# A change to a kernel

A Trainium2 kernel in raw Bass. Each change is traced through the code before it is run; then its result is given, and at the end why.

## The inputs

From the reference program:

~~~python
kernel_name = 'mk_hybrid_d2_jaxref_r8_174a96'
~~~

The reference program's inputs, by name, type and shape:

~~~text
L0_attn_a_x: float32 [2, 1024, 128]
L0_attn_a_Wq: float32 [1024, 128]
L0_attn_a_Wk: float32 [256, 128]
L0_attn_a_Wv: float32 [256, 128]
L0_attn_a_Wo: float32 [128, 1024]
L0_attn_a_qA: float32 [8, 128]
L0_attn_a_qB: float32 [1024, 8]
L0_attn_a_kA: float32 [8, 128]
L0_attn_a_kB: float32 [256, 8]
L0_attn_a_vA: float32 [8, 128]
L0_attn_a_vB: float32 [256, 8]
L0_attn_a_oA: float32 [8, 1024]
L0_attn_a_oB: float32 [128, 8]
L0_attn_b_Wq: float32 [128, 128]
L0_attn_b_bq: float32 [128]
L0_attn_b_Wk: float32 [128, 128]
L0_attn_b_bk: float32 [128]
L0_attn_b_Wv: float32 [128, 128]
L0_attn_b_bv: float32 [128]
L0_attn_b_Wo: float32 [128, 128]
L0_attn_b_bo: float32 [128]
L0_ffn_gate_query: float32 [16, 128]
L0_ffn_log_temp: float32 []
L0_ffn_w1: float32 [16, 128, 512]
L0_ffn_b1: float32 [16, 512]
L0_ffn_w2: float32 [16, 512, 128]
L0_ffn_b2: float32 [16, 128]
L1_attn_a_Wq: float32 [128, 128]
L1_attn_a_Wk: float32 [128, 128]
L1_attn_a_Wv: float32 [128, 128]
L1_attn_a_Wo: float32 [128, 128]
L1_attn_b_time_decay: float32 [128]
L1_attn_b_time_first: float32 [128]
L1_attn_b_time_mix_k: float32 [1, 1, 128]
L1_attn_b_time_mix_v: float32 [1, 1, 128]
L1_attn_b_time_mix_r: float32 [1, 1, 128]
L1_attn_b_W_key: float32 [128, 128]
L1_attn_b_W_value: float32 [128, 128]
L1_attn_b_W_receptance: float32 [128, 128]
L1_attn_b_W_output: float32 [128, 128]
L1_ffn_ln1_w: float32 [128]
L1_ffn_c_attn_w: float32 [128, 384]
L1_ffn_c_proj_w: float32 [128, 128]
L1_ffn_ln2_w: float32 [128]
L1_ffn_router_w: float32 [128, 8]
L1_ffn_w1: float32 [128, 2048]
L1_ffn_w2: float32 [2048, 128]
~~~

## The kernel

This version passes the check below. Parts that the changes do not touch are left out, as marked.

~~~python
from contextlib import ExitStack, contextmanager
import concourse.bass as bass
from concourse import mybir
import numpy as np
F32 = mybir.dt.float32
U32 = mybir.dt.uint32
BF16 = mybir.dt.bfloat16
F32R = mybir.dt.float32r
ALU = mybir.AluOpType
ACT = mybir.ActivationFunctionType
AX = mybir.AxisListType.X
P = 128
B, T = 2, 1024
NT = T // P
TT = B * NT
N = B * T
HALF = 512
MASKED = -1.0e30
NQ, NKV, HD, RANK = 16, 4, 64, 8
REP = NQ // NKV
LORA_SCALE = 16 / RANK
NH, HD8 = 16, 8
# ... lines 23 to 27 left out
class Stage:
    def __init__(self, nc, ctx):
        self.nc, self.ctx = nc, ctx
        self.pool = [ctx.enter_context(nc.semaphore(f"stage_sem{n}")) for n in range(26)]
        self.names = {}
    def sb(self, name, shape, dt=F32):
        self.names[name] = self.names.get(name, 0) + 1
        if self.names[name] > 1:
            name = f"{name}_{self.names[name]}"
        return self.ctx.enter_context(self.nc.sbuf_tensor(name, shape, dt))
@contextmanager
def phase(S, n_sems):
    sems = S.pool[:n_sems]
    with S.nc.Block() as block:
        yield block, sems
    nums = [s.num for s in sems]
    S.nc.multi_engine_barrier(list(S.nc.engines), sems_to_clear=range(min(nums), max(nums) + 1))
class Chain:
    def __init__(self, eng, sem):
        self.eng, self.sem, self.n = eng, sem, 0
# ... lines 48 to 53 left out
    def link(self, ins):
        self.mark(ins)
        self.wait()
def load(S, pairs):
    with phase(S, 1) as (block, (landed,)):
        @block.sync
        def _(sp):
            for dst, src in pairs:
                sp.dma_start(dst, src).then_inc(landed, 16)
            sp.wait_ge(landed, 16 * len(pairs))
def layer_norm(S, src, wcol=None):
# ... lines 65 to 90 left out
        def _(act):
            act.wait_ge(var_ready, 1)
            act.activation(S.rstd[:], S.rstd[:], ACT.Sqrt).then_inc(std_ready, 1)
            for g in range(TT // 4):
                act.wait_ge(tp_ready, g + 1)
                act.activation(S.XTf[:, g * HALF:(g + 1) * HALF], S.PS[:, g % 2, :], ACT.Copy,
                               scale=1.0 if wcol is None else wcol).then_inc(tp_read, 1)
class Unit:
    def __init__(self, chains, dst, bias=None, add_scale=None, rows=P, func=None, scale=None,
                 row_bias=None):
        self.chains, self.dst, self.bias, self.add_scale, self.rows = chains, dst, bias, add_scale, rows
        self.func, self.scale, self.row_bias = func, scale, row_bias
def products(S, units):
    on_dve = [u.add_scale is not None or u.row_bias is not None or (n % 2 == 0 and u.func is None) for n, u in enumerate(units)]
    before = [sum(on_dve[:n + 1]) for n in range(len(units))]
    def used(u):
        return max(sl.stop for sl, _ in u.chains)
# ... lines 108 to 148 left out
def channel_units(S, w, dst, src=None, bias=None, func=None, scale=None):
# ... lines 150 to 152 left out
def token_units(S, w, dst, src=None, add_scale=None, bias=None):
    src = S.XTf if src is None else src
    units = []
# ... lines 156 to 160 left out
def units_of(nk):
    out = []
    for side in range(2):
        js = range(4 * side, 4 * side + 4)
        for kt in range(nk(js[-1])):
            out.append((side, kt, P * next(n for n, j in enumerate(js) if nk(j) > kt)))
    return out
# ... lines 168 to 171 left out
def schedule(nh, nk, lead, group, row_sums, after):
    units, groups = units_of(nk), row_groups(nk)
    L = max(len(units), 5)
    behind = (2 * L + 4 if len(groups) < NT else L + L // 2 + 1) if lead else 0
    at = [[] for _ in range(nh * L + behind + 12)]
# ... lines 177 to 187 left out
        for u, (side, kt, c0) in enumerate(units):
# ... lines 189 to 197 left out
def attention(S, F, nh, nk, tri, use_max):
    units, groups = units_of(nk), row_groups(nk)
    nu, nr, lead, PS = len(units), len(groups), use_max, S.PS
    at = schedule(nh, nk, lead, F.group, F.row_sums, F.after)
    BUFS, BUFP = 4, S.Pt.shape[1]
    with phase(S, 26) as (block, sems):
        (v_step, rows_ready, max_done, split_done, c_split, c_turned, c_copied, cols_ready, exp_done, hi_act, hi_dve,
         lo_pool, lo_dve, pv_done, div_step, divided, row_summed, spread_done) = sems[:18]
        loaded, c_loaded = sems[18:22], sems[22:26]
# ... lines 207 to 233 left out
        def c_psum(h):
            return rows_bank(("turn", h, 0), 64)[0:F.parts_rows, :].bitcast(BF16)
# ... lines 236 to 261 left out
        def _(pool):
            def values(h):
                if h < F.n_values:
                    if h >= F.v_bufs:
                        pool.wait_ge(pv_done, (h - F.v_bufs + 1) * nu)
                    F.prepare_v(pool, h, v_step)
            values(0)
            values(1)
            for events in at:
                for what, h, i in events:
                    U = h * nu + i
# ... lines 273 to 277 left out
        def _(pe):
# ... lines 279 to 292 left out
            for events in at:
                for what, h, i in events:
# ... lines 295 to 314 left out
                    elif what == "cols":
                        side, kt, c0 = units[i]
                        U = h * nu + i
# ... lines 318 to 329 left out
                        bank = PS[:, banks[U % len(banks)], :]
                        ins = F.cols_mm(pe, h, kt, bank[:, c0:HALF], side * HALF + c0, (side + 1) * HALF, hid is None)
                        if hid is not None:
                            ins = pe.matmul(bank[:, hid[0]], S.ident_b[:], hid[1], start=False, stop=True,
                                            skip_group_check=True)
# ... lines 335 to 338 left out
                    elif what == "values_hi":
                        side, kt, c0 = units[i]
                        U = h * nu + i
# ... lines 342 to 346 left out
                        if whole(U):
                            pe.wait_ge(exp_done, U + 1)
                            pe.matmul(out, F.v_tile(h, kt).bitcast(F32), S.Pt[:, U % BUFP, c0:HALF], start=start,
                                      stop=(h + 1) % F.group == 0 and kt == nk(4 * side + 3) - 1,
                                      skip_group_check=True).then_inc(pv_done, 1)
                        else:
                            hi_made(pe, U)
                            pe.matmul(out, F.v_tile(h, kt), S.Ph[:, U % BUFP, c0:HALF], start=start, stop=False,
                                      skip_group_check=True)
                    elif what == "values_lo" and not whole(h * nu + i):
                        side, kt, c0 = units[i]
                        U = h * nu + i
                        lo_made(pe, U)
                        pe.matmul(PS[0:F.m, 6 + side, c0:HALF], F.v_tile(h, kt), S.Pl[:, U % BUFP, c0:HALF],
                                  start=False, stop=(h + 1) % F.group == 0 and kt == nk(4 * side + 3) - 1,
                                  skip_group_check=True).then_inc(pv_done, 1)
        @block.vector
        def _(dve):
            own = Chain(dve, split_done)
# ... lines 366 to 373 left out
            for events in at:
                for what, h, i in events:
# ... lines 376 to 395 left out
                    elif what == "split":
                        U, c0 = h * nu + i, units[i][2]
                        if maker(U, F.hi_every, "act") == "dve":
                            dve.wait_ge(exp_done, U + 1)
                            if U >= BUFP:
                                dve.wait_ge(pv_done, U - BUFP + 1)
                            dve.tensor_copy(S.Ph[:, U % BUFP, c0:HALF], S.Pt[:, U % BUFP, c0:HALF]).then_inc(hi_dve, 1)
                        if maker(U, F.lo_every, "pool") == "dve":
                            lo_part(dve, U, c0, lo_dve)
                    elif what == "divide":
                        dve.wait_ge(pv_done, h * nu + last_unit(units, i) + 1)
# ... lines 407 to 412 left out
        def _(act):
            for events in at:
                for what, h, i in events:
                    if what == "cols":
                        side, kt, c0 = units[i]
                        U = h * nu + i
                        act.wait_ge(cols_ready, U + 1)
                        if U >= BUFP:
                            act.wait_ge(pv_done, U - BUFP + 1)
                        b, bank = U % BUFP, PS[:, banks[U % len(banks)], c0:HALF]
                        if maker(U, F.hi_every, "act") == "act":
                            act.activation(S.Ph[:, b, c0:HALF], bank, ACT.Exp).then_inc(hi_act, 1)
                        act.activation(S.Pt[:, b, c0:HALF], bank, ACT.Exp).then_inc(exp_done, 1)
                    elif what == "row_sum":
                        j = groups[i][0]
                        act.wait_ge(max_done, h * nr + i + 1)
                        if i == 0 and h >= 2:
                            act.wait_ge(c_turned, h - 1)
                        if h or i:
# ... lines 432 to 516 stand in the diff
                    xb = chunks[n][0]
# ... lines 518 to 541 stand in the diff
    group, n_load, n_values, v_bufs, v_steps, m = 1, 0, 1, 1, 2, P
    row_sums, parts_rows, n_c = True, 6 * NT, 2
    whole_every, hi_every, lo_every = 0, 4, 3
    after = 3, 4, 1
    def __init__(self, S, Kh, Kl, V, OT):
        self.S, self.Kh, self.Kl, self.V, self.OT = S, Kh, Kl, V, OT
    def rows_mm(self, pe, h, j, out, c0, c1, stop):
        q = self.S.Qw[:, h, j * P:(j + 1) * P]
        b = h // REP
        pe.matmul(out, q, self.Kh[:, b, c0:c1], start=True, stop=False, skip_group_check=True)
        return pe.matmul(out, q, self.Kl[:, b, c0:c1], start=False, stop=stop, skip_group_check=True)
    def cols_mm(self, pe, h, kt, out, q0, q1, stop):
        q, b = self.S.Qw[:, h, q0:q1], h // REP
        pe.matmul(out, self.Kh[:, b, kt * P:(kt + 1) * P], q, start=True, stop=False, skip_group_check=True)
        pe.matmul(out, self.Kl[:, b, kt * P:(kt + 1) * P], q, start=False, stop=False, skip_group_check=True)
        return pe.matmul(out, self.S.ones_b[:], self.S.crow[:, h % 4, q0:q1], start=False, stop=stop, skip_group_check=True)
    def c_rows(self, h):
        return [self.S.crow[0:3, h % 4, :], self.S.irow[0:3, h % 4, :]]
    def prepare_v(self, pool, h, step):
        hi, lo, v = self.S.Vm[:, :, :, 0:HD], self.S.Vm[:, :, :, HD:P], self.V[:, :, :, 0:HD]
        pool.tensor_copy(hi, v).then_inc(step, 1)
        pool.wait_ge(step, 1)
        pool.tensor_tensor(lo, v, hi.bitcast(F32), ALU.subtract).then_inc(step, 1)
    def v_tile(self, h, kt):
        return self.S.Vm[:, h // REP, kt, :]
    def spread(self, pe, h, side, out):
        return pe.matmul(out, self.S.ones_b[:], self.S.irow[:, h % 4, side * HALF:(side + 1) * HALF], start=True, stop=True)
    def divide(self, dve, h, side, step, divided, inv):
        S, n, ch = self.S, 2 * h + side, slice(HD * (h % 2), HD * (h % 2 + 1))
        bank, o = S.PS[:, 6 + side, :], S.Ou[ch, side, :]
        dve.tensor_copy(o, bank[HD:P, :]).then_inc(step, 1)
        dve.wait_ge(step, 2 * n + 1)
        dve.tensor_tensor(o, bank[0:HD, :], o, ALU.add).then_inc(step, 1)
        dve.wait_ge(step, 2 * n + 2)
        dve.tensor_tensor(self.OT[ch, h // REP, h % REP // 2, side * HALF:(side + 1) * HALF], o, inv[ch, :], ALU.mult).then_inc(divided, 1)
def attention_l0a(S, D):
    with ExitStack() as ctx:
        outer, S.ctx = S.ctx, ctx
        V = S.sb("l0a_v", [P, B, NT, P])
        Kh, Kl = S.sb("l0a_kh", [P, B, T], F32R), S.sb("l0a_kl", [P, B, T], F32R)
        S.Qw = S.sb("l0a_qw", [P, B * REP, T], F32R)
        S.crow, S.irow = S.sb("l0a_crow", [P, 4, T], BF16), S.sb("l0a_irow", [P, 4, T], BF16)
        S.Vm, S.Ou = S.sb("l0a_vm", [P, B, NT, P], F32R), S.sb("l0a_ou", [P, 2, HALF])
        S.idle = S.sb("l0a_idle", [P, T], BF16)
# ... lines 586 to 588 left out
        OT = S.sb("l0a_ot", [P, B, 2, T])
# ... lines 590 to 593 left out
            def _(pool):
                pool.memset(S.crow[:], 0.0)
                pool.memset(S.irow[:], 0.0)
        with S.nc.Fori(0, NKV) as g:
# ... lines 598 to 604 left out
            with ExitStack() as S.ctx:
# ... lines 606 to 608 left out
                for b in range(B):
                    heads = [(slice(HD * (h % 2), HD * (h % 2 + 1)), S.Qw[0:HD, REP * b + h, :], S.Qw[HD:P, REP * b + h, :])
# ... lines 611 to 615 left out
            Vf, units = V.rearrange("p b t c -> p (b t) c"), []
# ... lines 617 to 624 left out
            units = []
# ... lines 626 to 632 left out
        S.ctx = outer
def rope_project(S, x, jobs, cosT, sinT, t_cos, t_sin, t_sum, t_hi):
    units = [(job, n) for job in jobs for n in range(T // HALF)]
    with phase(S, 6) as (block, (bank_ready, bank_read, summed, hi_done, lo_done, copied)):
        @block.tensor
        def _(pe):
            for u, ((b, w, ws, scale, targets), n) in enumerate(units):
                if u >= 2:
                    pe.wait_ge(bank_read, 2 * (u - 1))
                xn = x[:, b, n * HALF:(n + 1) * HALF]
                pe.matmul(S.PS[:, 2 * (u % 2), :], w, xn, start=True, stop=True)
                pe.matmul(S.PS[:, 2 * (u % 2) + 1, :], ws, xn, start=True, stop=True).then_inc(bank_ready, 1)
        @block.vector
        def _(dve):
# ... lines 647 to 653 left out
            for u, ((b, w, ws, scale, targets), n) in enumerate(units):
                t0 = n * HALF
# ... lines 656 to 666 left out
        def _(pool):
            for u, ((b, w, ws, scale, targets), n) in enumerate(units):
                pool.wait_ge(bank_read, 2 * (u + 1))
                if u >= 2:
                    pool.wait_ge(lo_done, u - 1)
                    pool.wait_ge(copied, u - 1)
                pool.tensor_tensor(t_sum[:, u % 2, :], t_cos[:, u % 2, :], t_sin[:, u % 2, :], ALU.add).then_inc(summed, 1)
        @block.scalar
        def _(act):
            for u, ((b, w, ws, scale, targets), n) in enumerate(units):
                act.wait_ge(summed, u + 1)
                act.activation(t_hi[:, u % 2, :], t_sum[:, u % 2, :], ACT.Copy, scale=scale).then_inc(hi_done, 1)
                for ch, hi, lo in targets:
                    ins = act.activation(hi[:, n * HALF:(n + 1) * HALF], t_sum[ch, u % 2, :], ACT.Copy, scale=scale)
                ins.then_inc(copied, 1)
def moe_l0(S, D):
    with ExitStack() as ctx:
        outer, S.ctx = S.ctx, ctx
        tA, dA = S.sb("snk_t", [P, NT, B * E0]), S.sb("snk_d", [P, NT, B * E0])
        R = B * E0
# ... lines 687 to 691 left out
        diag = S.sb("diag_tmp", [P, 2, P])
# ... lines 693 to 705 left out
        PS = S.PS
# ... lines 707 to 841 left out
        with phase(S, 4) as (block, (h_ready, gelu_done, eo_ready, eo_read)):
# ... lines 843 to 876 left out
            def _(pool):
                for s in range(NS - POOL_SLOTS, NS):
                    pool.tensor_scalar(OHT[:, s, :], S.iota[:], idxc[:, s:s + 1], gc[:, s:s + 1],
                                       ALU.is_equal, ALU.mult)
            @block.vector
            def _(dve):
                for q in range(4):
                    for s in range(q * (NS - POOL_SLOTS) // 4, (q + 1) * (NS - POOL_SLOTS) // 4):
                        dve.tensor_scalar(OHT[:, s, :], S.iota[:], idxc[:, s:s + 1], gc[:, s:s + 1],
                                          ALU.is_equal, ALU.mult)
                    dve.wait_ge(eo_ready, 4 * (q + 1))
                    for b in range(B):
                        dve.tensor_tensor(EO[:, b, q, :], PS[:, 2 + 2 * (q % 2) + b, 0:P], b2[:, q, :],
                                          ALU.add).then_inc(eo_read, 1)
        units = []
        for b in range(B):
            for t4 in range(NT // 4):
                chains = [(slice(k * P, (k + 1) * P),
                           [(OHT[:, b * 4 + q, (4 * t4 + k) * P:(4 * t4 + k + 1) * P], EO[:, b, q, :]) for q in range(4)])
                          for k in range(4)]
                t0 = b * NT + 4 * t4
                units.append(Unit(chains, S.X[:, t0:t0 + 4, :].rearrange("p t c -> p (t c)"), add_scale=1.0))
        products(S, units)
        S.ctx = outer
# ... lines 901 to 907 stand in the diff
            norm, half_bo = S.sb("l0b_norm", [P, 4, NT, NH]), S.sb("l0b_half_bo", [P, P])
            products(S, token_units(S, w["q"], QKt[:, 0], bias=bias[:, 0, :]) + token_units(S, w["k"], QKt[:, 1], bias=bias[:, 1, :])
                     + token_units(S, w["v"], V.rearrange("p (t c) -> p t c", c=P), bias=bias[:, 2, :]))
            chunks = [(QKt[:, i, NT * b:NT * (b + 1), :], (Q, K)[i][:, b * T:(b + 1) * T]) for i in range(2) for b in range(B)]
            with phase(S, 9) as (block, (squared, summed, rooted, inverse, done, divided, turned, copied, halved)):
                @block.scalar
                def _(act):
                    for c, (x, out) in enumerate(chunks):
                        act.activation(sq[:, c], x, ACT.Square).then_inc(squared, 1)
                    for c in range(4):
                        act.wait_ge(summed, c + 1)
                        act.activation(norm[:, c], norm[:, c], ACT.Sqrt).then_inc(rooted, 1)
                    for c, (x, out) in enumerate(chunks):
                        act.wait_ge(turned, c + 1)
                        banks = S.PS[:, 2 * (c % 2):2 * (c % 2) + 2, :].rearrange("p a c -> p (a c)")
                        act.activation(out, banks, ACT.Copy).then_inc(copied, 1)
                @block.vector
                def _(dve):
                    ch = Chain(dve, done)
                    def total(c):
                        dve.wait_ge(squared, c + 1)
                        dve.tensor_reduce(norm[:, c], sq[:, c].rearrange("p t (h e) -> p t h e", e=HD8), AX,
                                          ALU.add).then_inc(summed, 1)
                    total(0)
                    for c, (x, out) in enumerate(chunks):
# ... lines 933 to 937 left out
                        heads = x.rearrange("p t (h e) -> p t h e", e=HD8)
                        dve.scalar_tensor_tensor(heads, heads, L0B_SCALE if c < B else 1.0,
                                                 norm[:, c].unsqueeze(3).to_broadcast([P, NT, NH, HD8]), ALU.mult,
                                                 ALU.mult).then_inc(divided, 1)
                @block.tensor
                def _(pe):
                    for c, (x, out) in enumerate(chunks):
                        pe.wait_ge(divided, c + 1)
                        if c >= 2:
                            pe.wait_ge(copied, c - 1)
                        for t in range(NT):
                            m = pe.transpose(S.PS[:, 2 * (c % 2) + t // 4, t % 4 * P:(t % 4 + 1) * P], x[:, t, :], S.ident[:])
                        m.then_inc(turned, 1)
                @block.gpsimd
                def _(pool):
                    pool.tensor_scalar(half_bo[:], bias[:, 3, :], 0.5, None, ALU.mult).then_inc(halved, 1)
# ... lines 954 to 970 stand in the diff
    with ExitStack() as ctx:
        outer, S.ctx = S.ctx, ctx
        Y = S.sb("l1f_y", [P, TT, P])
        with phase(S, 1) as (block, (copied,)):
            @block.vector
            def _(dve):
                dve.tensor_copy(Y[:], S.XN[:]).then_inc(copied, 1)
# ... lines 978 to 988 stand in the diff
        moe_l1(S, D, Y)
        with phase(S, 1) as (block, (added,)):
            @block.vector
            def _(dve):
                dve.tensor_tensor(S.X[:], S.X[:], Y[:], ALU.add).then_inc(added, 1)
        S.ctx = outer
def moe_l1(S, D, Y):
    lo, ex = S.sb("rt_l", [P, TT, E1]), S.sb("rt_e", [P, TT, E1])
    mx, sm = S.sb("rt_m", [P, TT]), S.sb("rt_s", [P, TT])
    t8, i8, if8 = S.sb("rt_t8", [P, TT, 8]), S.sb("rt_i8", [P, TT, 8], U32), S.sb("rt_f8", [P, TT, 8])
    gate, g2 = S.sb("rt_g", [P, TT, E1]), S.sb("rt_g2", [P, TT, E1])
    H = S.sb("l1f_h", [P, 4, N])
    W1, W2 = S.sb("l1f_w1", [P, 2, 2 * F1]), S.sb("l1f_w2", [P, 2, 4, P])
    PS = S.PS
    def load_pair(sp, i, pair, landed):
        sp.dma_start(W1[:, i, :], D["l1f_w1"][pair]).then_inc(landed, 16)
        sp.dma_start(W2[:, i, :, :], D["l1f_w2"][pair].rearrange("(f p) c -> p f c", p=P)).then_inc(landed, 16)
    with phase(S, 5) as (block, (routed, shifted, exped, done, first)):
        @block.sync
        def _(sp):
            load_pair(sp, 0, 0, first)
            sp.wait_ge(first, 32)
        psr = PS[:, 0, 0:TT * E1].rearrange("p (t e) -> p t e", e=E1)
        @block.tensor
        def _(pe):
            for t in range(TT):
                m = pe.matmul(psr[:, t, :], S.XTf[:, t * P:(t + 1) * P], S.w["router"], start=True, stop=True)
            m.then_inc(routed, 1)
        @block.scalar
        def _(act):
            act.wait_ge(shifted, 1)
            act.activation(ex[:], lo[:], ACT.Exp).then_inc(exped, 1)
        @block.vector
        def _(dve):
            ch = Chain(dve, done)
            def wide(x):
# ... lines 1025 to 1050 left out
            def _(sp):
                load_pair(sp, 1, body * 2 + 1, landed)
                sp.wait_ge(y_ready, 8)
                load_pair(sp, 0, body * 2 + 2, following)
                sp.wait_ge(landed, 32)
                sp.wait_ge(following, 32)
# ... lines 1057 to 1079 left out
            def _(act):
                for u in range(32):
                    f, n = divmod(u % 16, 4)
                    act.wait_ge(h_ready, u + 1)
                    if u == 16:
                        act.wait_ge(y_ready, 8)
                    act.activation(H[:, f, n * HALF:(n + 1) * HALF], PS[:, u % 4, :], ACT.Gelu).then_inc(gelu_done, 1)
# ... lines 1087 to 1098 left out
def rwkv(S, D):
    with ExitStack() as ctx:
        outer, S.ctx = S.ctx, ctx
# ... lines 1102 to 1104 left out
        K, V, R = (S.sb(f"rw_{x}", [P, N]) for x in "kvr")
# ... lines 1106 to 1121 left out
            def _(act):
                act.activation(wdec[:], S.tdecay[:], ACT.Exp).then_inc(to_act, 1)
# ... lines 1124 to 1126 left out
            def _(act):
                for i in range(3):
                    act.activation(split_b(mixes[i]), Xs[:, :, 1:T1], ACT.Copy, scale=S.tmix[:, i:i + 1]).then_inc(scaled, 1)
            @block.vector
            def _(dve):
                for i in range(3):
                    dve.wait_ge(scaled, i + 1)
                    out = split_b(mixes[i])
                    dve.scalar_tensor_tensor(out, Xs[:, :, 0:T], om[:, i:i + 1], out, ALU.mult, ALU.add)
        products(S, [unit for name, dst, src in (("k", K, mix), ("v", V, A), ("r", R, Bc))
                     for unit in channel_units(S, S.w["rwkv"][name], dst, src=src, func=ACT.Sigmoid if name == "r" else None)])
# ... lines 1138 to 1191 left out
        S.ctx = outer
SQUARES = ["l0b_q", "l0b_k", "l0b_v", "l0b_o", "l1a_q", "l1a_k", "l1a_v", "l1a_o", "c_proj",
           "rw_k", "rw_v", "rw_r", "rw_o"]
PACKED = [(n, P) for n in SQUARES + ["ident", "hidden", "hidden_t", "group", "ones"]] + [
# ... lines 1196 to 1199 left out
        S = Stage(nc, ctx)
        S.X, S.XN = S.sb("x_res", [P, TT, P]), S.sb("x_norm", [P, TT, P])
        S.XTf = S.sb("x_norm_t", [P, N])
        S.stats, S.mv, S.rstd = S.sb("ln_stats", [P, TT, 6]), S.sb("ln_mv", [P, TT, 2]), S.sb("ln_rstd", [P, TT])
        S.PS = ctx.enter_context(nc.psum_tensor("psum_banks", [P, 8, HALF], F32))
        packed, c0, at = S.sb("packed", [P, sum(w for _, w in PACKED)]), 0, {}
        for name, w in PACKED:
            at[name], c0 = packed[:, c0:c0 + w], c0 + w
        S.ident, S.group, S.ones, S.iota, S.tokid = (at[x] for x in ("ident", "group", "ones", "iota", "tokid"))
        S.ln1, S.ln2, S.tmix, S.tdecay, S.tfirst = (at[x] for x in ("ln1", "ln2", "tmix", "tdecay", "tfirst"))
        S.gq = at["gq"]
        S.rowmask = S.sb("rowmask", [P, 4, 96])
        S.ident_b, S.ones_b, S.tri_q = (S.sb(x, [P, P], BF16) for x in ("ident_b", "ones_b", "tri_q"))
        S.tri_k = S.sb("tri_k", [P, HALF], BF16)
        S.w = {"L0_attn_b": {x: at[f"l0b_{x}"] for x in "qkvo"}, "L1_attn_a": {x: at[f"l1a_{x}"] for x in "qkvo"},
               "c_attn": at["c_attn"], "c_proj": at["c_proj"], "router": at["router"],
               "rwkv": {x: at[f"rw_{x}"] for x in "kvro"}}
        S.b_rows = S.sb("b_rows", [P, 4, P])
        S.ltemp = S.sb("ltemp", [P, 1])
        S.nmax, S.cs, S.ct = S.sb("neg_max", [P, 2, NT]), S.sb("c_split", [P, 2, 6, NT], BF16), S.sb("c_turned", [6 * NT, 2, P], BF16)
        S.rsum = S.sb("row_sums", [P, 2, NT])
        S.q_parts, S.k_parts = (nc.dram_tensor(n, (NH, 3, HD8, B, T), BF16).ap() for n in ("q_parts", "k_parts"))
# ... lines 1222 to 1227 left out
            def _(dve):
                dve.memset(S.ones_b[:], 1.0)
                dve.tensor_copy(S.ident_b[:], S.ident[:])
                dve.tensor_copy(S.tri_q[:], at["hidden"])
                dve.tensor_copy(S.tri_k.rearrange("p (r q) -> p r q", q=P), at["hidden_t"].unsqueeze(1).to_broadcast([P, 4, P]))
# ... lines 1233 to 1238 left out
            def _(sp):
                sp.dma_start(out.rearrange("(t p) c -> p t c", p=P), S.X[:]).then_inc(stored, 16)
                sp.wait_ge(stored, 16)
# ... lines 1242 to 1247 left out
    cols = []
    for g in range(NKV):
        q, k, v = [], [], []
        for pair in range(2):
# ... lines 1252 to 1254 left out
        for order in (half, swap):
# ... lines 1256 to 1290 left out
    inv = (f(1) / np.power(f(10000.0), np.arange(0, HD, 2, dtype=f) / f(HD))).astype(f)
# ... lines 1292 to 1307 left out
~~~

## The check

Each version is built for the chip and then run in the instruction-level simulator with its race detector on. The run must end, and the outputs must be finite and agree with the reference within bounds. A version can fail by a data race, a semaphore race, a deadlock, NaN or inf, wrong values, a read of memory that it has not written, or a refusal by the build. The simulator fills memory that was never written with NaN and refuses most reads of bytes that still belong to an earlier tile.

## Change 1, to the kernel above

~~~diff
--- before.py
+++ after.py
@@ -432,85 +432,284 @@
                             act.wait_ge(row_summed, h * nr + i)
                         act.activation(S.idle[:], rows_bank(("rows", h, i), T), ACT.Exp, bias=S.nmax[:, h % 2, j:j + 1],
                                        accum_out=S.rsum[:, h % 2, j:j + 1]).then_inc(row_summed, 1)
+PBUFS, LAG = 4, 2
+def row_jobs(nk):
+    if nk(NT - 1) == 1:
+        return [("window", (i,), 0) for i in range(4)]
+    wide = [("wide", (i,), j) for j in (7, 6, 5, 4) for i in range(4)]
+    small = [("two", (a, a + 1), j) for j in (3, 2) for a in (0, 2)] + [("four", (0, 1, 2, 3), j) for j in (1, 0)]
+    out = []
+    for n, job in enumerate(wide):
+        out.append(job)
+        if n % 3 == 1 and small:
+            out.append(small.pop(0))
+    return out + small
+def side_jobs(ng, nu, nk, use_max, lead):
+    steps = [[] for _ in range(ng * nu + LAG + 5)]
+    if use_max:
+        per, last = row_jobs(nk), max(1, nu - 3)
+        for g in range(ng):
+            if g < lead:
+                steps[0] += [("rows", g, job) for job in per] + [("turn", g, 0)]
+            else:
+                s0 = 1 + (g - lead) * nu
+                for n, job in enumerate(per):
+                    steps[s0 + n * last // len(per)].append(("rows", g, job))
+                steps[s0 + last].append(("turn", g, 0))
+    units = units_of(nk)
+    for g in range(ng):
+        for side in range(2):
+            steps[1 + g * nu + last_unit(units, side) + LAG + 2].append(("divide", g, side))
+    return steps
+def four_heads(S, AO, nk, tri, use_max, SLOTS):
+    units, PS, nu, ng = units_of(nk), S.PS, len(units_of(nk)), B * NH // 4
+    lead = 0 if not use_max else 2 if nu < 4 else 1
+    steps = side_jobs(ng, nu, nk, use_max, lead)
+    order = [e for events in steps for e in events]
+    number = {e: n for n, e in enumerate(order)}
+    last_rows = {g: max((n for n, e in enumerate(order) if e[0] == "rows" and e[1] == g), default=-1) for g in range(ng)}
+    hpe, base, width = (1, 4, 2 * HALF) if use_max else (2, 2, HALF)
+    K = 75 if use_max else 72
+    total = ng * nu
+    def masked_units(U):
+        return sum(meets(units[V % nu]) for V in range(U + 1))
+    def meets(unit):
+        side, kt, _ = unit
+        return tri == "window" or 4 * side <= kt < 4 * side + 4
+    with phase(S, 19) as (block, sems):
+        (cols_ready, exp_done, masked, pv_done, evicted, job_ready, job_read, split_done, c_split, c_copied,
+         summed) = sems[:11]
+        loaded, c_loaded = sems[11:15], sems[15:19]
+        def pair(e, w):
+            m = number[e] % 2
+            return PS.rearrange("p a c -> p (a c)")[:, m * width:m * width + w]
+        def c_psum(g):
+            return pair(("turn", g, 0), 64)[0:96, :].bitcast(BF16)
+        def slot(g, i):
+            return 4 * (g % SLOTS) + i
+        @block.sync
+        def _(sp):
+            def load_group(g):
+                if g >= SLOTS:
+                    sp.wait_ge(cols_ready, (g - SLOTS + 1) * nu * 4 // hpe)
+                b, h0 = divmod(4 * g, NH)
+                for i in range(4):
+                    for part in range(3):
+                        sp.dma_start(S.Qst[24 * part:24 * (part + 1), slot(g, i), :],
+                                     S.q_parts[h0 + i, part, :, b, :].unsqueeze(0).to_broadcast([3, HD8, T])).then_inc(loaded[g % SLOTS], 16)
+                    sp.dma_start(S.Kst[0:72, slot(g, i), :],
+                                 S.k_parts[h0 + i, :, :, b, :].rearrange("j r t -> (j r) t").unsqueeze(0).to_broadcast([3, 24, T])).then_inc(loaded[g % SLOTS], 16)
+            def load_c(g):
+                sp.wait_ge(c_copied, g + 1)
+                for part in range(3):
+                    sp.dma_start(S.Qst[72 + part:73 + part, slot(g, 0):slot(g, 0) + 4, :],
+                                 S.ct[32 * part:32 * (part + 1), g % 2, :]).then_inc(c_loaded[g % SLOTS], 16)
+            for g in range(min(SLOTS, ng)):
+                load_group(g)
+            for g in range(ng):
+                if use_max:
+                    if g == 0:
+                        for early in range(lead):
+                            load_c(early)
+                    if g + lead < ng:
+                        load_c(g + lead)
+                if g + SLOTS < ng:
+                    load_group(g + SLOTS)
+        @block.tensor
+        def _(pe):
+            def cols(U, i):
+                (g, u), n = divmod(U, nu), (4 * U + i) // hpe
+                side, kt, c0 = units[u]
+                if i == 0 and u == 0:
+                    pe.wait_ge(loaded[g % SLOTS], 256 * (g // SLOTS + 1))
+                    if use_max:
+                        pe.wait_ge(c_loaded[g % SLOTS], 48 * (g // SLOTS + 1))
+                if i % hpe == 0 and n >= 2:
+                    pe.wait_ge(exp_done, n - 1)
+                m = pe.matmul(PS[:, base + n % 2 * hpe + i % hpe, c0:HALF], S.Kst[0:K, slot(g, i), kt * P:(kt + 1) * P],
+                              S.Qst[0:K, slot(g, i), side * HALF + c0:(side + 1) * HALF], start=True, stop=True)
+                if i % hpe == hpe - 1:
+                    m.then_inc(cols_ready, 1)
+            def values(U):
+                g, u = divmod(U, nu)
+                side, kt, c0 = units[u]
+                b, h0 = divmod(4 * g, NH)
+                pe.wait_ge(exp_done, 4 * (U + 1) // hpe)
+                if meets(units[u]):
+                    pe.wait_ge(masked, masked_units(U))
+                if kt == 0 and g >= 1:
+                    pe.wait_ge(evicted, 2 * (g - 1) + side + 1)
+                for i in range(4):
+                    m = pe.matmul(PS[32 * i:32 * (i + 1), 6 + side, c0:HALF], S.Vx[:, NT * b + kt, h0 + i, :],
+                                  S.Pt[:, U % PBUFS, i, c0:HALF], start=kt == 0, stop=u == last_unit(units, side),
+                                  skip_group_check=True)
+                m.then_inc(pv_done, 1)
+            def scores(e):
+                _, g, (kind, heads, j) = e
+                if number[e] == 0 or order[number[e] - 1][:2] != ("rows", g):
+                    pe.wait_ge(loaded[g % SLOTS], 256 * (g // SLOTS + 1))
+                where = pair(e, 2 * HALF)
+                def piece(i, jq, at, w, first):
+                    return pe.matmul(where[:, at:at + w], S.Qst[0:72, slot(g, i), jq * P:(jq + 1) * P],
+                                     S.Kst[0:72, slot(g, i), 0:w], start=first, stop=False, skip_group_check=True)
+                def hide(out, n):
+                    return pe.matmul(out, S.ident_b[:], S.tri_q[:].unsqueeze(1).to_broadcast([P, n, P]), start=False, stop=True,
+                                     skip_group_check=True)
+                if kind == "wide":
+                    w = (j + 1) * P
+                    pe.matmul(where[:, 0:HALF], S.Qst[0:72, slot(g, heads[0]), j * P:(j + 1) * P],
+                              S.Kst[0:72, slot(g, heads[0]), 0:HALF], start=True, stop=True, skip_group_check=True)
+                    pe.matmul(where[:, HALF:w], S.Qst[0:72, slot(g, heads[0]), j * P:(j + 1) * P],
+                              S.Kst[0:72, slot(g, heads[0]), HALF:w], start=True, stop=False, skip_group_check=True)
+                    m = hide(where[:, w - P:w].unsqueeze(1), 1)
+                elif kind == "two":
+                    w = (j + 1) * P
+                    for n, i in enumerate(heads):
+                        piece(i, j, HALF * n, w, True)
+                        m = hide(where[:, HALF * n + w - P:HALF * n + w].unsqueeze(1), 1)
+                elif kind == "four":
+                    w = (j + 1) * P
+                    by = HALF // w
+                    for n0 in range(0, 4, by):
+                        for n in range(n0, n0 + min(by, 4)):
+                            piece(heads[n], j, w * n, w, n == n0)
+                        m = hide(where[:, w * n0:w * n0 + HALF].rearrange("p (n c) -> p n c", c=w)[:, :, w - P:w], by)
+                else:
+                    for side in range(2):
+                        for n in range(4):
+                            piece(heads[0], 4 * side + n, HALF * side + P * n, P, n == 0)
+                        m = hide(where[:, HALF * side:HALF * (side + 1)].rearrange("p (n c) -> p n c", c=P), 4)
+                return m
+            def side_job(e):
+                n = number[e]
+                if n >= 2:
+                    pe.wait_ge(job_read, n - 1)
+                if e[0] == "rows":
+                    m = scores(e)
+                elif e[0] == "turn":
+                    pe.wait_ge(c_split, e[1] + 1)
+                    m = pe.transpose(c_psum(e[1]), S.cs[:, e[1] % 2].rearrange("p a j -> p (a j)"), S.ident_b[:])
+                else:
+                    out = 2 * e[1] + e[2]
+                    pe.wait_ge(evicted, out + 1)
+                    for t in range(4):
+                        m = pe.transpose(pair(e, HALF)[:, t * P:(t + 1) * P], S.Oc[:, out % 2, t * P:(t + 1) * P], S.ident[:])
+                m.then_inc(job_ready, 1)
+            for s, events in enumerate(steps):
+                U = s - 1
+                if 0 <= U < total:
+                    cols(U, 0)
+                    cols(U, 1)
+                if 0 <= U - LAG < total:
+                    values(U - LAG)
+                if 0 <= U < total:
+                    cols(U, 2)
+                    cols(U, 3)
+                for e in events:
+                    side_job(e)
+        @block.scalar
+        def _(act):
+            for s in range(len(steps)):
+                U = s - 1
+                if 0 <= U < total:
+                    side, kt, c0 = units[U % nu]
+                    if U >= PBUFS:
+                        act.wait_ge(pv_done, U - PBUFS + 1)
+                    for i in range(0, 4, hpe):
+                        n = (4 * U + i) // hpe
+                        act.wait_ge(cols_ready, n + 1)
+                        bank = base + n % 2 * hpe
+                        act.activation(S.Pt[:, U % PBUFS, i:i + hpe, c0:HALF], PS[:, bank:bank + hpe, c0:HALF], ACT.Exp).then_inc(exp_done, 1)
+                V = U - LAG - 1
+                if 0 <= V < total:
+                    (g, u), side = divmod(V, nu), units[V % nu][0]
+                    if u == last_unit(units, side):
+                        out = 2 * g + side
+                        act.wait_ge(pv_done, V + 1)
+                        if out >= 2:
+                            act.wait_ge(job_read, number["divide", (out - 2) // 2, out % 2] + 1)
+                        act.activation(S.Oc[:, out % 2, :], PS[:, 6 + side, :], ACT.Copy).then_inc(evicted, 1)
+        @block.gpsimd
+        def _(pool):
+            for U in range(total):
+                side, kt, c0 = units[U % nu]
+                if not meets(units[U % nu]):
+                    continue
+                pool.wait_ge(exp_done, 4 * (U + 1) // hpe)
+                n = HALF // P if tri == "window" else 1
+                block_of = S.Pt[:, U % PBUFS, :, c0:c0 + n * P]
+                pool.affine_select(block_of, block_of, pattern=[[0, 4], [0, n], [1, P]] if n > 1 else [[0, 4], [1, P]],
+                                   compare_op=ALU.is_ge, fill=0.0, base=0, channel_multiplier=-1).then_inc(masked, 1)
+        @block.vector
+        def _(dve):
+            own = Chain(dve, split_done)
+            def parts(g):
+                x, out = S.nmax[:, g % 2].rearrange("p i j -> p (i j)"), S.cs[:, g % 2]
+                dve.wait_ge(job_read, last_rows[g] + 1)
+                own.link(dve.tensor_copy(out[:, 0, :], x))
+                own.link(dve.tensor_tensor(x, x, out[:, 0, :], ALU.subtract))
+                own.link(dve.tensor_copy(out[:, 1, :], x))
+                own.link(dve.tensor_tensor(x, x, out[:, 1, :], ALU.subtract))
+                dve.tensor_copy(out[:, 2, :], x).then_inc(c_split, 1)
+            for events in steps:
+                for e in events:
+                    n, (what, g, job) = number[e], e
+                    if what == "rows":
+                        kind, heads, j = job
+                        dve.wait_ge(job_ready, n + 1)
+                        w = (j + 1) * P
+                        if kind == "window":
+                            scores, out = pair(e, 2 * HALF).rearrange("p (j k) -> p j k", k=P), S.nmax[:, g % 2, heads[0], :]
+                        elif kind == "two":
+                            scores, out = pair(e, 2 * HALF).rearrange("p (n k) -> p n k", n=2)[:, :, 0:w], S.nmax[:, g % 2, heads[0]:heads[1] + 1, j]
+                        else:
+                            scores = pair(e, len(heads) * w).rearrange("p (n k) -> p n k", k=w)
+                            out = S.nmax[:, g % 2, heads[0]:heads[-1] + 1, j]
+                        dve.tensor_reduce(out, scores, AX, ALU.max, negate=True).then_inc(job_read, 1)
+                        if n == last_rows[g]:
+                            parts(g)
+                    elif what == "turn":
+                        dve.wait_ge(job_ready, n + 1)
+                        if g >= 2:
+                            dve.wait_ge(c_loaded[(g - 2) % SLOTS], 48 * ((g - 2) // SLOTS + 1))
+                        dve.tensor_copy(S.ct[0:96, g % 2, :], c_psum(g)).then_inc(c_copied, 1)
+                        dve.wait_ge(c_copied, g + 1)
+                        dve.sem_inc(job_read, 1)
+                    else:
+                        side, (b, h0) = job, divmod(4 * g, NH)
+                        out = 2 * g + side
+                        dve.wait_ge(job_ready, n + 1)
+                        bank = pair(e, HALF).rearrange("p (t i r) -> p t i r", i=4, r=32)
+                        inv = S.rinv[:, out % 2]
+                        dve.reciprocal(inv, bank[:, :, :, HD8]).then_inc(summed, 1)
+                        dve.wait_ge(summed, out + 1)
+                        t0 = NT * b + 4 * side
+                        dve.tensor_tensor(AO[:, t0:t0 + 4, HD8 * h0:HD8 * (h0 + 4)].rearrange("p t (i d) -> p t i d", d=HD8),
+                                          bank[:, :, :, 0:HD8], inv.unsqueeze(3).to_broadcast([P, 4, 4, HD8]),
+                                          ALU.mult).then_inc(job_read, 1)
 def last_unit(units, side):
     return max(u for u, x in enumerate(units) if x[0] == side)
-class NarrowHeads:
-    group, n_load, n_values, v_bufs, v_steps, m = 4, 4, B * NH, 4, 1, 96
-    row_sums, parts_rows, n_c = False, 3 * NT, 1
-    def __init__(self, S, parts, OT, use_max):
-        self.after = (3, 4, 1) if use_max else (4, 6, 1)
-        self.whole_every, self.hi_every, self.lo_every = (0, 0, 3) if use_max else (0, 2, 2)
-        self.S, self.parts, self.OT = S, parts, OT
-    def load(self, sp, h, sem):
-        (qp, kp), (b, h0) = self.parts, divmod(h, NH)
-        for i in range(3):
-            sp.dma_start(self.S.Qst[24 * i:24 * (i + 1), h % 4, :],
-                         qp[h0, i, :, b, :].unsqueeze(0).to_broadcast([3, HD8, T])).then_inc(sem, 16)
-        sp.dma_start(self.S.Kst[0:72, h % 4, :],
-                     kp[h0, :, :, b, :].rearrange("j r t -> (j r) t").unsqueeze(0).to_broadcast([3, 24, T])).then_inc(sem, 16)
-    def rows_mm(self, pe, h, j, out, c0, c1, stop):
-        S = self.S
-        return pe.matmul(out, S.Qst[0:96, h % 4, j * P:(j + 1) * P], S.Kst[0:96, h % 4, c0:c1], start=True, stop=stop,
-                         skip_group_check=True)
-    def cols_mm(self, pe, h, kt, out, q0, q1, stop):
-        S = self.S
-        return pe.matmul(out, S.Kst[:, h % 4, kt * P:(kt + 1) * P], S.Qst[:, h % 4, q0:q1], start=True, stop=stop,
-                         skip_group_check=True)
-    def c_rows(self, h):
-        return [self.S.Qst[96:99, h % 4, :]]
-    def prepare_v(self, pool, h, step):
-        S, c, (b, h0) = self.S, HD8 * (h % 4), divmod(h, NH)
-        to = S.Vm[:, h % 4, :, 0:64].rearrange("p t (i c) -> p t i c", i=2)[:, :, :, c:c + HD8]
-        pool.tensor_copy(to, S.Vs[:, b, :, :, HD8 * h0:HD8 * (h0 + 1)]).then_inc(step, 1)
-    def v_tile(self, h, kt):
-        return self.S.Vm[:, h % 4, kt, :]
-    def divide(self, dve, h, side, step, divided):
-        S, (b, g) = self.S, divmod(h // 4, NH // 4)
-        n, cols, ch = 2 * (h // 4) + side, slice(side * HALF, (side + 1) * HALF), slice(32 * g, 32 * (g + 1))
-        bank, last = S.PS[:, 6 + side, :], g == NH // 4 - 1
-        done = 2 * n + 4 * b + 2 * (last and side)
-        if done:
-            dve.wait_ge(step, done)
-        dve.tensor_copy(S.Ou[ch, side, :], bank[32:64, :]).then_inc(step, 1)
-        dve.tensor_copy(S.Rs[ch, side, :], bank[64:96, :]).then_inc(step, 1)
-        dve.wait_ge(step, done + 1)
-        dve.tensor_tensor(S.Ou[ch, side, :], bank[0:32, :], S.Ou[ch, side, :], ALU.add).then_inc(divided, 1)
-        if last:
-            dve.wait_ge(step, done + 2)
-            dve.reciprocal(S.Rs[:, side, :], S.Rs[:, side, :]).then_inc(step, 1)
-            dve.wait_ge(step, done + 3)
-            dve.wait_ge(divided, n + 1)
-            dve.tensor_tensor(self.OT[:, b, cols], S.Ou[:, side, :], S.Rs[:, side, :], ALU.mult).then_inc(step, 1)
 def split_heads(S, jobs, V):
     chunks = [(split_b(x)[:, b, :], dst, b) for x, dst in jobs for b in range(B)]
     order = [(n, i) for pair in (range(0, 2), range(2, 4)) for i in range(3) for n in pair]
     made = {ni: k + 1 for k, ni in enumerate(order)}
     left = {ni: k + 1 for k, ni in enumerate(ni for ni in order if ni[1] < 2)}
-    with phase(S, 5) as (block, (part_done, rest_done, stored, zeroed, v_hi)):
+    with phase(S, 4) as (block, (part_done, rest_done, stored, zeroed)):
         @block.gpsimd
         def _(pool):
-            pool.memset(S.Kst[64:128, :, :], 0.0).then_inc(zeroed, 1)
+            pool.memset(S.Vx[:], 0.0).then_inc(zeroed, 1)
             pool.wait_ge(zeroed, 1)
-            pool.memset(S.Kst[96:99, :, :], 1.0).then_inc(zeroed, 1)
-            pool.wait_ge(zeroed, 2)
-            for h in (0, 1):
-                pool.tensor_copy(S.Vm[:, h, :, :], S.rowmask[:, h:h + 1, :].to_broadcast([P, NT, 96]))
+            pool.memset(S.Vx[:, :, :, HD8:HD8 + 1], 1.0)
             for b in range(B):
-                pool.wait_ge(v_hi, b + 1)
-                pool.tensor_tensor(S.Vs[:, b, :, 1, :], V[:, b], S.Vs[:, b, :, 0, :].bitcast(F32), ALU.subtract)
+                pool.tensor_copy(S.Vx[:, NT * b:NT * (b + 1), :, 0:HD8], V[:, b].rearrange("p t (h e) -> p t h e", e=HD8))
         @block.scalar
         def _(act):
             for n, i in order:
                 if i:
                     act.wait_ge(rest_done, left[n, i - 1])
                 act.activation(S.parts[:, n, i, :], chunks[n][0], ACT.Copy).then_inc(part_done, 1)
-                if (n, i) in ((1, 0), (1, 1)):
-                    act.activation(S.Vs[:, i, :, 0, :], V[:, i], ACT.Copy).then_inc(v_hi, 1)
-            for h in (2, 3):
-                act.activation(S.Vm[:, h, :, :], S.rowmask[:, h:h + 1, :].to_broadcast([P, NT, 96]), ACT.Copy)
         @block.vector
         def _(dve):
-            dve.memset(S.Qst[64:128, :, :], 0.0)
             for n, i in order:
                 if i < 2:
                     dve.wait_ge(part_done, made[n, i])
@@ -518,24 +717,48 @@
                     dve.tensor_tensor(xb, xb, S.parts[:, n, i, :], ALU.subtract).then_inc(rest_done, 1)
         @block.sync
         def _(sp):
+            for row in range(72, 75):
+                sp.dma_start(S.Kst[row:row + 1, :, :], S.ones_b[0:S.Kst.shape[1] * NT, :]).then_inc(stored, 16)
             for n, i in order:
                 sp.wait_ge(part_done, made[n, i])
                 dst, b = chunks[n][1:]
                 sp.dma_start(dst[:, i, :, b, :], S.parts[:, n, i, :]).then_inc(stored, 16)
-            sp.wait_ge(stored, 16 * len(order))
-def narrow_attention(S, Q, K, V, OT, nk, tri, use_max):
+            sp.wait_ge(stored, 16 * (len(order) + 3))
+def turn_tokens(S, AO, OT):
+    with phase(S, 3) as (block, (turned, dve_read, act_read)):
+        @block.tensor
+        def _(pe):
+            for g in range(TT // 4):
+                for k in range(4):
+                    m = pe.transpose(S.PS[:, g, k * P:(k + 1) * P], AO[:, 4 * g + k, :], S.ident[:])
+                m.then_inc(turned, 1)
+        @block.vector
+        def _(dve):
+            for g in range(0, TT // 4, 2):
+                dve.wait_ge(turned, g + 1)
+                dve.tensor_copy(OT[:, g * HALF:(g + 1) * HALF], S.PS[:, g, :]).then_inc(dve_read, 1)
+        @block.scalar
+        def _(act):
+            for g in range(1, TT // 4, 2):
+                act.wait_ge(turned, g + 1)
+                act.activation(OT[:, g * HALF:(g + 1) * HALF], S.PS[:, g, :], ACT.Copy).then_inc(act_read, 1)
+def narrow_attention(S, Q, K, V, nk, tri, use_max):
     with ExitStack() as ctx:
         outer, S.ctx = S.ctx, ctx
-        S.Qst, S.Kst = S.sb("q_stack", [P, 4, T], BF16), S.sb("k_stack", [P, 4, T], BF16)
-        S.parts = S.sb("parts", [P, 4, 3, T], BF16)
-        S.Vm = S.sb("v_masked", [P, 4, NT, 96], F32R)
-        S.Rs, S.Ou = S.sb("sum_inv", [P, 2, HALF]), S.sb("o_sum", [P, 2, HALF])
-        S.Pt, S.Ph, S.Pl = (S.sb(n, [P, 7, HALF], dt) for n, dt in (("probs", F32), ("probs_hi", F32R), ("probs_lo", F32R)))
-        S.Vs = S.sb("v_split", [P, B, NT, 2, P], F32R)
-        V = V.rearrange("p (b t c) -> p b t c", b=B, c=P)
-        split_heads(S, [(Q, S.q_parts), (K, S.k_parts)], V)
-        attention(S, NarrowHeads(S, (S.q_parts, S.k_parts), split_b(OT), use_max), B * NH, nk, tri, use_max)
+        SLOTS = 4 if len(units_of(nk)) < 4 else 3
+        S.Qst, S.Kst = S.sb("q_stack", [P, 4 * SLOTS, T], BF16), S.sb("k_stack", [P, 4 * SLOTS, T], BF16)
+        S.Vx = S.sb("v_ones", [P, TT, NH, 32])
+        AO = K.rearrange("p (t c) -> p t c", c=P)
+        with ExitStack() as S.ctx:
+            S.parts = S.sb("parts", [P, 4, 3, T], BF16)
+            split_heads(S, [(Q, S.q_parts), (K, S.k_parts)], V.rearrange("p (b t c) -> p b t c", b=B, c=P))
+        with ExitStack() as S.ctx:
+            S.Pt, S.Oc, S.rinv = S.sb("probs", [P, PBUFS, 4, HALF]), S.sb("o_sum", [P, 2, HALF]), S.sb("sum_inv", [P, 2, 4, 4])
+            S.nmax, S.cs, S.ct = S.sb("neg_max4", [P, 2, 4, NT]), S.sb("c_split4", [P, 2, 3, 4 * NT], BF16), S.sb("c_turned4", [P, 2, P], BF16)
+            four_heads(S, AO, nk, tri, use_max, SLOTS)
+        turn_tokens(S, AO, Q)
         S.ctx = outer
+    return Q
 def split_b(t):
     return t.rearrange("p (b t) -> p b t", b=B)
 class WideHeads:
@@ -901,7 +1124,7 @@
 def attention_l0b(S, D):
     with ExitStack() as ctx:
         outer, S.ctx = S.ctx, ctx
-        Q, K, V, OT = (S.sb(f"l0b_{x}", [P, N]) for x in "qkvo")
+        Q, K, V = (S.sb(f"l0b_{x}", [P, N]) for x in "qkv")
         w, bias = S.w["L0_attn_b"], S.b_rows
         with ExitStack() as S.ctx:
             QKt, sq = S.sb("l0b_qk_t", [P, 2, TT, P]), S.sb("l0b_sq", [P, 4, NT, P])
@@ -954,17 +1177,17 @@
                     pool.wait_ge(halved, 1)
                     pool.tensor_tensor(S.X[:], S.X[:], half_bo[:].unsqueeze(1).to_broadcast([P, TT, P]), ALU.add)
         S.ctx = ctx
-        narrow_attention(S, Q, K, V, OT, lambda j: j + 1, "diag", False)
+        OT = narrow_attention(S, Q, K, V, lambda j: j + 1, "diag", False)
         products(S, token_units(S, w["o"], S.X, src=OT, add_scale=0.5))
         S.ctx = outer
 def attention_l1a(S, D):
     with ExitStack() as ctx:
         outer, S.ctx = S.ctx, ctx
-        Q, K, V, OT = (S.sb(f"l1a_{x}", [P, N]) for x in "qkvo")
+        Q, K, V = (S.sb(f"l1a_{x}", [P, N]) for x in "qkv")
         w = S.w["L1_attn_a"]
         products(S, channel_units(S, w["q"], Q, scale=HD8 ** -0.5) + channel_units(S, w["k"], K)
                  + token_units(S, w["v"], V.rearrange("p (t c) -> p t c", c=P)))
-        narrow_attention(S, Q, K, V, OT, lambda j: 1, "window", True)
+        OT = narrow_attention(S, Q, K, V, lambda j: 1, "window", True)
         products(S, token_units(S, w["o"], S.X, src=OT, add_scale=1.0))
         S.ctx = outer
 def block_l1(S, D):
@@ -978,11 +1201,11 @@
         layer_norm(S, Y, wcol=S.ln1[:])
         with ExitStack() as inner:
             S.ctx = inner
-            Q, K, V, OT = (S.sb(f"l1f_{x}", [P, N]) for x in "qkvo")
+            Q, K, V = (S.sb(f"l1f_{x}", [P, N]) for x in "qkv")
             wa = S.w["c_attn"]
             products(S, channel_units(S, wa[:, 0:P], Q, scale=HD8 ** -0.5) + channel_units(S, wa[:, P:2 * P], K)
                      + token_units(S, wa[:, 2 * P:3 * P], V.rearrange("p (t c) -> p t c", c=P)))
-            narrow_attention(S, Q, K, V, OT, lambda j: j + 1, "diag", True)
+            OT = narrow_attention(S, Q, K, V, lambda j: j + 1, "diag", True)
             products(S, token_units(S, S.w["c_proj"], Y, src=OT, add_scale=1.0))
         S.ctx = ctx
         layer_norm(S, Y, wcol=S.ln2[:])
~~~

### Trace

1. The hunks in order.
 - `row_jobs`, `side_jobs` and `four_heads` are added. They use PSUM banks 0-7, buffers Qst/Kst/Vx/Pt/Oc/rinv/nmax/cs/ct, and 19 pool semaphores.
 - `NarrowHeads` is removed.
 - `split_heads` has 4 semaphores. It fills Vx and sends ones by DMA to Kst rows 72-74.
 - `turn_tokens` is new and uses banks 0-3 in pairs up to TT//4.
 - `narrow_attention` is rewritten with scoped pools; AO aliases K and the result aliases Q.
 - Three callers drop the "o" buffer and use the returned OT.

2. Job order, diag with use_max. nk(7)=8, so side 0 has kt 0..3 and side 1 has kt 0..7: nu=12. For side 0, c0 is P times the first n with n+1>kt, giving 0,128,256,384. For side 1, kt 0-4 give 0 and then 128,256,384. ng=2*16//4=8, lead=1, SLOTS=3. For the window, nk=1 gives units (0,0,0) and (1,0,0): nu=2, lead=2, SLOTS=4.

3. PSUM map. With use_max, hpe=1 and base=4, so cols use banks 4 and 5, and jobs use m*1024 columns: banks 0-1 or 2-3. PV uses banks 6 and 7. Without it, hpe=2 and base=2: cols use 2-3 or 4-5, and jobs (width 512) use bank 0 or 1. No overlap. `scores` runs only when use_max, so `pair(e, 2*HALF)` stays inside its width.

4. PV output `PS[32*i:32*(i+1), 6+side, c0:HALF]` starts at partitions 0,32,64,96 with M=32, distinct column tiles. At kt=0, c0=0, start clears each quadrant over the full bank. Later kt has start False and the same or a narrower column range, accumulating. The operands Vx and Pt are both F32 with K=128. Each head touches its own quadrant, so the group bits stay apart.

5. Does the next group overwrite bank 6+side before eviction? At kt==0 and g>=1, PE waits `evicted >= 2*(g-1)+side+1`, and eviction is in out order 2g+side. ACT evicts at V=U-LAG-1 when u is last_unit: side 0 at u=3, side 1 at u=11. PE's values(V) happens in step V+1+LAG; ACT evicts at step V+LAG+2, after its exps for U=V+3. That exp needs cols(V+3) on PE, which occurs in PE step V+4. Window, nu=2: values at V=2 (g=1, side 0) waits evicted>=1, i.e. out 0 at V=0. ACT step 4 evicts after exp U=3, whose cols lie in PE step 4. PE values(2) lies in step 5. No circle there.

6. PBUFS: ACT at U waits `pv_done >= U-3`. values(U-4) sits at PE step U-1, earlier than cols(U) at step U+1. PE exp_done wait: `n>=2` waits n-1 exps. With hpe=1, n=4U+i: cols(U,0) needs exp_done>=4U-1, i.e. through n-2. ACT does those in step U. values(U-2) waits exp_done 4(U-1). With hpe=2, values waits 2(U-1) and cols(U,2) has n=2U+1, wait 2U, supplied by earlier exps. Fine, no circle.

7. Divide placement: step 1+g*nu+last+LAG+2, so V's divide is at step V+5. PE waits evicted(out+1), done in ACT step V+4, after exp U=V+3 whose cols are in PE step V+4. The list length is ng*nu+7; the last divide index is 1+ng*nu-1+4=ng*nu+4. It fits, and ACT's V loop reaches total-1 at s=total+3. Does ACT's Oc wait hang? Out>=2 waits job_read of the divide two outs before, window: out at V waits divide at V-2, PE step V+3, while ACT is in step V+4 after exp V+3, needing cols and an earlier pv_done. DVE performs the divide in order, preceded by rows in `steps`; rows of a later group need `loaded`, covered next.

8. Load waits. load_group(g) waits `cols_ready >= (g-SLOTS+1)*nu*4//hpe`; slots free after all cols of group g-SLOTS. Rows for that group read earlier than its cols on PE. Do cols consumption include Qst K rows 72-74? They are read only by cols. SP order, diag max, SLOTS=3: loads 0,1,2; load_c(0); g=0: load_c(1), load_group(3) waits cols_ready 48; g=1: load_c(2), load_group(4)... load_c(2) needs c_copied 3, turn of group 2, during group 1's cols. Rows of group 3 occur during group 2's cols: s0=1+24, loaded before then after group 0. load_c(1) is during group 0; then load_group(3) waits for group 0 end; then load_c(2) needs turn 2 at step 1+12+9=22. PE cols of group 2 begins step 25 and waits c_loaded, satisfied. No circle.

9. Window, SLOTS=4, lead=2: load_c 0,1; g=0: load_c(2), load_group(4) waits cols_ready 8 = one group; rows of g=2 at step s0=1, group 4 at s0=5, cols of group 4 at step 9. load_c(2) needs turn 2 at step 2; last=max(1,-1)=1. load_c(3): turn 3 at step 4. Rows 4 at step 5; cols of group 0 done at step 2. Good. Loads per group: 16 DMAs of 16=256, matching; c: 3*16=48. Can a later group's increment fill an earlier wait? Same-slot reload follows cols_ready after PE passed the wait. DVE's wait on c_loaded for g-2 is at turn g, with slots reused only after cols(g-2)... c_loaded[(g-2)%SLOTS] next increments for g-2+SLOTS, whose turn is later on DVE than turn g. Ordered.

10. ct and Qst rows. load_c moves `S.ct[32*part:32*(part+1), g%2, :]` (32 rows of 128) into Qst[72+part, 4 slots, T]: 4096 elements each. c index is (i,j) = 32 per part; sequence i then j*128 is consistent. The Qst rows 72-74 overwritten for slot reuse: load_c(g) follows c_copied(g), but it must also follow cols of g-SLOTS. SP issued load_group(g) after the cols_ready wait, and load_c(g) comes later in the queue for g>=SLOTS: group 3 loaded at g=0, load_c(3) at g=2. Closed.

11. cs reuse: DVE `parts(g)` writes cs[:, g%2] after turn g-2 has been read; DVE itself waited job_ready of that turn. In lead=2, parts(0), turn 0 on DVE, parts(1). The nmax writer for g follows parts(g-2) on the same engine; first reads by job_read wait. The last of `parts` reads x in `tensor_copy(out[:,2,:], x)` with only c_split incremented; the next write to nmax[g%2] is by g+2, after turn g's job_ready, which PE posts after c_split. Closed. `own.link` waits are on split_done.

12. job_read counting: each job increments once, in DVE order equal to `order`; turn does `sem_inc` after c_copied wait. Is `dve.sem_inc` ordered after earlier tensor_reduce increments? c_copied waiting proves that copy; earlier DVE jobs' increments could be pending only if copy completes before them, and VectorE's queue is FIFO. Split chains and rows precede the turn: with the last row's reduce awaited by job_read in parts(g). Divides between them can precede the turn: a divide's tensor_tensor then a copy then the wait; strict FIFO and same semaphore on one engine. The existence of `sem_inc` as a DVE method is not printed elsewhere; the Trainium skill does not say.

13. rinv: two slots by out%2, reciprocal rewritten after two outs; the tensor_tensor reader at out-2 is on the same queue, followed by another job. A detector wanting proof: reciprocal at out waits job_ready(n), where PE waited job_read n-1, covering jobs up to n-2; the out-2 divide is at most n-2. Closed by `pe.wait_ge(job_read, n - 1)`.

14. Spaces: tile bytes per partition for narrow attention, diag: Q,K,V 24 KiB (N=2048 F32, 8 KiB each); Qst+Kst 12*1024*2*2=48 KiB; Vx 16*16*32*4=32 KiB; parts 24 KiB, or Pt 4*4*512*4=32 KiB plus Oc 4 KiB. About 140 KiB on top of residents. Window: Qst+Kst 64 KiB, total about 156. Residents: X, XN, XTf 24 KiB; packed 13+5 squares of 512 B plus c_attn and more, perhaps 20 KiB; block_l1 adds Y 8 KiB. Removed: old 16+16+24+12+8+42+32 KiB = 150 plus OT 8. Window is 156-24=132 inside against 150 before; it shrinks.

15. `S.Kst[row:row+1,:,:]` from `S.ones_b[0:S.Kst.shape[1]*NT, :]`: shape[1]=12 gives 96 partitions, 96*128=12288=12*1024. For SLOTS=4, 16*8=128. Good. ones_b is all ones, so c rows in Kst are 1. Rows 72-74 without use_max are never read (K=72).

16. Race in split_heads: Vx memset, wait, memset ones column, then copies into columns 0-7. The second memset covers column 8 only; disjoint. V read only. The phase barrier separates. `for pair in ...` chunks in XB unchanged. AO aliases K: K is last read in split_heads (parts written, subtraction in place), and AO is written in four_heads afterward. OT aliases Q, likewise.

17. Mask: pool affine_select over Pt after exp; keep where q - k >= 0 with k the partition. For diag units kt within side, c0 is the diagonal block. Values wait masked. For the window, all 4 blocks: units have kt=0 with n=4: pattern [0,n] over blocks keeps q%128>=k, which with cols using only K of tile kt=0 would mean all queries attend the first 128 keys. The old `nk=1, tri="window"` had the same unit shape, while `piece(heads[0], 4*side+n, ..., P)` reads Kst columns 0:w likewise, consistent within itself. The PV waits on `masked` by count, Pool being in order.

18. Does ACT exp rewrite Pt while Pool still masks? U>=4 waits pv_done, which follows masked. Is Pt at U nonneg finite without max? Window/diag max subtracts through the c rows; the -max sign is via negate=True. For diag without max, l0b is normalised, as before.

19. Scores "wide": first bank start True, stop True; second bank from HALF to w, j=4 gives w=640, 128 columns, hide accumulates. "two": w=384 or 512, one bank per head. "four": j=1 has w=256, by=2: n0=0,2; first starts the bank, second start False overwrites cleared bits. hide output rearranges a 512 slice to [P,2,128] with moving broadcast of tri_q, [P,by,P]. j=0: w=128, by=4. DVE view `pair(e, 4*w)` matches. For "two", `n=2` over 1024 sliced 0:w matches. `hide` with `unsqueeze(1)` gives [P,1,128]. In the window, `kind` j=0 on DVE rearranges 8 blocks. The second-bank or second-head piece without a prior start in "four" at n0=2 starts bank 1. Correct. On the DVE a single instruction reads two banks; PE is on the other pair.

20. Turn: `pe.transpose(c_psum)` writes bf16 [96,128] from cs [128,96], 64 fp32 columns bitcast to 128 bf16. DVE copies it to ct rows 0:96. Operand start 0. Earlier code did the same kind of turn. The job_ready increment rides on the transpose.

21. Divide: PE transposes Oc blocks [128,128] to bank [token, 32i+r]; column 8 is the sum. Vx columns 9-31 are zero, so finite. The out-order AO slice t0=8b+4side is [P,4,32]; matches `bank[:,:,:,0:8]`. DVE inputs: one PSUM and one SBUF. AO 2-source legal. Oc written on ACT after divide read; evicted guards PE.

22. `turn_tokens`: TT//4=4 banks 0-3, DVE even, ACT odd; `turned` counts banks. `products` afterwards reads Q as src. Precision: probabilities and V are F32 through a plain matmul rather than F32R splits, giving no loss. rinv is written before read via `summed`.

23. Semaphores: phase(S,19) takes 19 of 26; sems[11:15] and [15:19] hold four each. `loaded` in SLOTS=4 uses all. Several DMAs share one `loaded` semaphore but the wait is for the full 256, so intermediate counts do not matter. The wait on `cols_ready` in SP reads thresholds monotonic. `cols_ready` increments n+1 on PE only.

24. Weighing: waits form no circle, PSUM regions are disjoint, aliases are separated by barriers and buffers shrink. The riskiest new accesses are Qst slot reuse, closed by `sp.wait_ge(cols_ready, ...)`, and Oc reuse, closed by `act.wait_ge(job_read, ...)`. Remaining doubt lies in `sem_inc` mixed with instruction increments on job_read and in F32 column-tiled matmuls. The forecast is a pass.

Verdict before the run: it passes the check (chance of passing: 71 in 100).

### Result

The version produced NaN or inf.

~~~text
NonfiniteError: dt.float32@psum_banks_set+2048:[[4096, 128], [1, 512]]_acted has 1054 nonfinite elements, 1.6082763671875%
~~~

## Trying a fix

The message names 1054 nonfinite elements over 128 partitions and 512 columns of `psum_banks`; offset 2048 in a row of 4096 is bank 4. With `use_max`, `base` is 4 and `hpe` is 1, so ACT's one-bank `ACT.Exp` in `four_heads` reads it. `scores` applies `hide` before the row maximum, so `nmax` bounds visible keys only. `cols` adds the c rows but no mask; `affine_select` clears hidden entries only after Exp. A hidden score far above that maximum overflows to inf there. The new `cols` matmul, closing with `stop=True` unmasked, set this off. Hidden entries must be kept finite in Exp, here by making them large and negative before it. Taking the maximum over hidden keys could underflow visible sums, so the mask belongs in `cols`, covering window and diagonal units.

~~~diff
--- before.py
+++ after.py
@@ -527,6 +527,12 @@
                 if i % hpe == 0 and n >= 2:
                     pe.wait_ge(exp_done, n - 1)
-                m = pe.matmul(PS[:, base + n % 2 * hpe + i % hpe, c0:HALF], S.Kst[0:K, slot(g, i), kt * P:(kt + 1) * P],
-                              S.Qst[0:K, slot(g, i), side * HALF + c0:(side + 1) * HALF], start=True, stop=True)
+                bank, hidden = base + n % 2 * hpe + i % hpe, use_max and meets(units[u])
+                m = pe.matmul(PS[:, bank, c0:HALF], S.Kst[0:K, slot(g, i), kt * P:(kt + 1) * P],
+                              S.Qst[0:K, slot(g, i), side * HALF + c0:(side + 1) * HALF], start=True, stop=not hidden,
+                              skip_group_check=True)
+                if hidden:
+                    wide = HALF if tri == "window" else P
+                    m = pe.matmul(PS[:, bank, c0:c0 + wide], S.ident_b[:], S.tri_k[:, 0:wide], start=False, stop=True,
+                                  skip_group_check=True)
                 if i % hpe == hpe - 1:
                     m.then_inc(cols_ready, 1)
~~~

The identity matmul adds `tri_k` to exactly the blocks that Pool selects, so Exp sees a large negative number at hidden entries and a nonpositive one, up to rounding, at visible ones. `cols_ready` still rises once per bank, now on the last matmul, and no tile is added. `tri_k` likely holds the transposed mask, since its source values are not printed. The remaining risk is a later fault that the early stop hid, in either maximum-using attention. Chance of passing: 77 in 100.

The patched version passed the check.

The passing run confirms the cause. The patch cures the fault: with `use_max`, hidden scores reach Exp already masked, so they no longer overflow. That `tri_k` holds the transposed mask was an inference from `at["hidden_t"]`, and the pass bears it out. The patched version was not run on a chip. With `use_max`, Pool's `affine_select` and the wait on `masked` stay although they are no longer needed. Without `use_max`, hidden scores still reach Exp unmasked and Pool's select is still needed; the passing run shows no inf there.

## Why change 1 failed

The subtracted maximum bounds only the scores that it was taken over. Hidden scores must therefore be masked before the exp, or be kept finite by some other bound. The rule comes from the arithmetic of exp and from the check, which lists inf as a failure and, as the message shows, refuses it even where a later instruction would overwrite it. Before the change, the mask matmul with `hid[1]` in `attention` came before the exp of these calls; which blocks `hid` covers is set in left-out lines.

On a chip (not run) the harm looks absent: `fill=0.0` replaces those elements, and `values` waits on `masked`. By the code, then, only the checker objects to an inf on the way.

The trace in hindsight. Step 18 asked the right question, "Is Pt at U nonneg finite without max?", and closed it with "max subtracts through the c rows". It assumed that the maximum covers every score given to exp. Step 17 noted that the mask comes "after exp" and checked its geometry and its wait, but did not ask what exp makes of the hidden scores before it. Step 1 never listed the loss of the mask matmul `pe.matmul(bank[:, hid[0]], S.ident_b[:], hid[1], start=False, stop=True`. The patched version puts such a matmul back for the calls with `use_max`.

Step 14 miscounts. `v_split` is 2·8·2·128·4 bytes = 16 KiB, not 32, and one 16 KiB term is extra: the old buffers are 16+24+12+8+42+16 = 118 KiB, or 126 with OT. The window version needs 64+32+32+4 = 132 KiB plus about 1.25, so it grows by about 7 KiB. "It shrinks", and "buffers shrink" in step 24, are false for the window call. No space failure followed.

To carry over. When a change moves a mask from before an exp to after it, check which scores the subtracted maximum covers; a maximum over visible keys does not bound the hidden ones, and this check rejects an inf even where it is later overwritten.
